# A change to a kernel

A Trainium2 kernel in raw Bass. Each change is traced through the code before it is run; then its result is given, and at the end why.

## The inputs

From the reference program:

~~~python
kernel_name = 'mk_gnn_resnorm_d2_gnn_r8_9e4f00'
~~~

The reference program's inputs, by name, type and shape:

~~~text
x: float32 [1250, 768]
src: int32 [20000]
dst: int32 [20000]
edge_weight1: float32 [20000, 1]
L0_gnn_W_ah: float32 [768, 768]
L0_gnn_b_ah: float32 [768]
L0_gnn_W0: float32 [768, 768]
L0_gnn_a_src0: float32 [4, 192]
L0_gnn_a_dst0: float32 [4, 192]
L0_gnn_b0: float32 [768]
L0_gnn_W1: float32 [768, 768]
L0_gnn_a_src1: float32 [4, 192]
L0_gnn_a_dst1: float32 [4, 192]
L0_gnn_b1: float32 [768]
L0_gnn_W2: float32 [768, 768]
L0_gnn_a_src2: float32 [4, 192]
L0_gnn_a_dst2: float32 [4, 192]
L0_gnn_b2: float32 [768]
L0_gnn_W_out: float32 [2304, 768]
L0_gnn_b_out: float32 [768]
L1_gnn_W1: float32 [768, 2048]
L1_gnn_a1_src: float32 [4, 512]
L1_gnn_a1_dst: float32 [4, 512]
L1_gnn_b1: float32 [2048]
L1_gnn_W2: float32 [2048, 768]
L1_gnn_a2_src: float32 [1, 768]
L1_gnn_a2_dst: float32 [1, 768]
L1_gnn_b2: float32 [768]
~~~

## The kernel

This version passes the check below. Parts that the changes do not touch are left out, as marked.

~~~python
import concourse.bass as bass
from concourse import mybir
from contextlib import ExitStack
F32 = mybir.dt.float32
F32R = mybir.dt.float32r
BF16 = mybir.dt.bfloat16
U16 = mybir.dt.uint16
I16 = mybir.dt.int16
I32 = mybir.dt.int32
ALU = mybir.AluOpType
ACT = mybir.ActivationFunctionType
AX = mybir.AxisListType
N = 1250
D = 768
E = 20000
T = 125
NT = N // T
KD = D // 128
RUN = 4
ER = E // (RUN * T)
# ... lines 21 to 26 stand in the diff
HC0 = C0 + 2
H1, C1 = 4, 512
HALF1 = C1 // 2
DH = N // 2
# ... lines 31 to 45 left out
        sb = lambda name, shape, dt: ctx.enter_context(nc.sbuf_tensor(f"{name}_{n}", shape, dt))
        pb = lambda name, shape: ctx.enter_context(nc.psum_tensor(f"{name}_{n}", shape, F32))
        sems = []
        def sem(name):
            sems.append(nc.alloc_semaphore(f"{name}_{n}"))
            return sems[-1]
# ... lines 52 to 68 left out
        self.eng, self.sem, self.n = eng, sem, 0
# ... lines 70 to 73 left out
def counts_and_x1(nc, core, src, dst, x, w_ah, b_ah, w_gat, a_gat):
    ident, CT, G, x1T = core.ident, core.CT, core.G, core.x1T
    BT = 2 * T
    NB = NT // 2
    CH = [(0, 418), (418, 416), (834, 416)]
    with ExitStack() as ctx:
        sb, pb, sem = core.tools(ctx)
        dst_ends = sb("dst_ends", [ER, 2], F32)
        edge_col = sb("edge_col", [T, 2, RUN, 2 * ER], F32)
        tile_lo = sb("tile_lo", [NT, 2], F32)
        tile_lo_i = sb("tile_lo_i", [NT, 1], I32)
        run_no_i = sb("run_no_i", [NT, ER], I32)
        meets = sb("meets", [NT, 3, ER], F32)
# ... lines 87 to 89 left out
        node_no = sb("node_no", [T, N], I16)
        src_hot = sb("src_hot", [T, RUN, N], BF16)
        dst_hot = sb("dst_hot", [T, RUN, T], BF16)
        BY_DVE = RUN // 2
# ... lines 94 to 99 stand in the diff
        count_row = sb("count_row", [T, N], F32)
        edge_f = count_row[0:ER, 0:2 * RUN * T].rearrange("p (a e) -> p a e", a=2)
        w_raw = core.G_room[:, NT - 3:NT, :].rearrange("p t n -> p (t n)")[:, 0:4 * D].bitcast(F32).rearrange("p (a d) -> p a d", a=2)
        w_hi = sb("w_hi", [128, KD, D], F32R)
        w_lo = sb("w_lo", [128, KD, D], F32R)
        bias = sb("bias_ah", [128, KD], F32)
        x_in = core.first_room[0:T, 0:2 * D].rearrange("p (a d) -> p a d", a=2)
        xT_hi = sb("xT_hi", [128, KD, BT], F32R)
        xT_lo = sb("xT_lo", [128, KD, BT], F32R)
        x1_f = sb("x1_f", [128, 2, 2 * BT], F32)
        edge_i = x1_f[0:ER].rearrange("p a n -> p (a n)")[:, 0:2 * RUN * T].bitcast(I32).rearrange("p (a e) -> p a e", a=2)
# ... lines 111 to 117 stand in the diff
        steps = sem("steps")
        edges_turned = sem("edges_turned")
        cols_ready = sem("cols_ready")
        ranges_ready = sem("ranges_ready")
# ... lines 122 to 126 left out
        one_set = sem("one_set")
# ... lines 128 to 130 left out
        row_staged = sem("row_staged")
        mask_done = sem("mask_done")
# ... lines 133 to 141 left out
        x1_hi_done = sem("x1_hi_done")
        x1_lo_done = sem("x1_lo_done")
        weighed = ScoreWeights(nc, sb, sem, "wa0_by", 1, PAIR, 3, CONVS * H0 // 2 * KD, KD, 2, room=core.first_room[:, 2 * D:])
# ... lines 145 to 152 stand in the diff
                if k >= 2:
                    sp.wait_ge(w_split, 2 * (k - 1))
                sp.dma_start(w_raw[:, k % 2, :], w_ah[k * 128:(k + 1) * 128, :]).then_inc(w_in[k % 2], 16)
            for b in range(1, NB):
# ... lines 157 to 159 left out
        def _(pool):
            pool.iota(node_no[:], [[1, N]], base=0, channel_multiplier=0).then_inc(consts, 1)
            pool.iota(tile_lo_i[:], [[0, 1]], base=0, channel_multiplier=T).then_inc(consts, 1)
            pool.iota(run_no_i[:], [[1, ER]], base=0, channel_multiplier=0).then_inc(consts, 1)
# ... lines 164 to 167 left out
            for m in (band, ident_b, zeros_b):
                pool.memset(m[:], 0.0).then_inc(consts, 1)
            pool.wait_ge(consts, 6)
            pool.affine_select(out=ident_b[:], in_=ident_b[:], compare_op=ALU.not_equal, fill=1.0, base=0,
                               pattern=[[-1, T]], channel_multiplier=1).then_inc(consts, 1)
# ... lines 173 to 178 stand in the diff
                pool.wait_ge(w_split, 2 * k + 1)
                pool.tensor_tensor(w_lo[:, k, :], w_raw[:, k % 2, :], w_hi[:, k, :].bitcast(F32),
                                   ALU.subtract).then_inc(w_split, 1)
            weighed.loads(pool, lambda n: w_gat[n // KD, n % KD * 128:(n % KD + 1) * 128, :].rearrange("p (u c) -> p u c", u=1),
                          lambda g: a_gat[g:g + 1].rearrange("o a c -> o (a c)").broadcast_to([128, 2 * PAIR]))
        @block.vector
# ... lines 185 to 200 stand in the diff
            step(v.scalar_tensor_tensor(meets[:, 1, :], run_no_i[:], float(-ER), meets[:, 0, :], ALU.add, ALU.mult))
            step(v.scalar_tensor_tensor(meets[:, 2, :], run_no_i[:], 1.0, meets[:, 0, :], ALU.add, ALU.mult))
            step(v.tensor_reduce(out=range_f[:, 2:3], in_=meets[:, 1, :], axis=AX.X, op=ALU.min))
# ... lines 204 to 217 stand in the diff
                        at = bass.ds(first + j, 1)
                        hot = v.tensor_scalar(src_hot[:, h, :], node_no[:], edge_col[:, 0, h, at], None, ALU.is_equal)
                        if h < BY_DVE:
# ... lines 221 to 230 stand in the diff
            def rest_of_x(b, g):
                dve.wait_ge(xhi_done, b * 3 + (g + 1))
                v.tensor_tensor(xT_lo[:, 2 * g:2 * g + 2, :],
                                p_x[:, g % 2, 0:2 * BT].rearrange("p (k n) -> p k n", k=2),
                                xT_hi[:, 2 * g:2 * g + 2, :].bitcast(F32), ALU.subtract).then_inc(xlo_done, 1)
            def rest_of_x1(b, g):
                dve.wait_ge(x1_hi_done, b * 3 + (g + 1))
                at = bass.ds(b * BT, BT)
# ... lines 239 to 265 stand in the diff
                first = act.value_load(range_i[0:1, 0, bass.ds(t, 1)], min_val=0, max_val=ER - 1)
                count = act.value_load(range_i[0:1, 1, bass.ds(t, 1)], min_val=1, max_val=ER)
                before = act.value_load(range_i[0:1, 2, bass.ds(t, 1)], min_val=0, max_val=ER * NT)
                with act.Fori(0, count) as j:
                    at = bass.ds(first + j, 1)
                    for h in range(BY_ACT):
                        act.wait_ge(dst_ready, (before + j) * BY_ACT + (h + 1))
                        nc.scalar.activation(apart[:, h, :], node_no[:, bass.ds(t * T, T)], ACT.Square,
                                             bias=edge_col[:, 1, BY_DVE + h, at], scale=-1.0).then_inc(dst_apart, 1)
                    for h in range(BY_ACT):
                        act.wait_ge(dst_apart, (before + j) * BY_ACT + (h + 1))
                        act.wait_ge(hot_free, (before + j) * RUN + (BY_DVE + h + 1))
                        nc.scalar.activation(dst_hot[:, BY_DVE + h, :], apart[:, h, :], ACT.Relu, bias=one_col[:], scale=-1.0).then_inc(dst_ready, 1)
            def stage_row(t):
                act.wait_ge(counted, t + 1)
                act.wait_ge(mask_done, t + 1)
                act.wait_ge(row_turned, t * 3 + 1)
# ... lines 283 to 288 stand in the diff
                    act.wait_ge(row_turned, t * 3 + (i + 2))
                    nc.scalar.activation(CT[:, 4 * i:4 * i + k, bass.ds(t * T, T)],
                                         p_turn[0:T, i, 0:k * T].rearrange("p (k q) -> p k q", q=T),
                                         ACT.Copy).then_inc(ct_done, 1)
            def round_x(b, g):
                act.wait_ge(x_turned, b * 3 + (g + 1))
                nc.scalar.activation(xT_hi[:, 2 * g:2 * g + 2, :],
                                     p_x[:, g % 2, 0:2 * BT].rearrange("p (k n) -> p k n", k=2),
                                     ACT.Copy).then_inc(xhi_done, 1)
            def keep_x1(b, g):
# ... lines 299 to 305 left out
                for m in range(2):
                    last = nc.scalar.activation(x1_f[:, g % 2, m * BT:(m + 1) * BT], p_x[:, (g + 1) % 2, m * BT:(m + 1) * BT],
                                                ACT.Relu, bias=bias[:, 2 * g + m:2 * g + m + 1])
                last.then_inc(x1_relu, 1)
                act.wait_ge(x1_relu, b * 3 + (g + 1))
                nc.scalar.activation(x1T[0][:, 2 * g:2 * g + 2, bass.ds(b * BT, BT)],
                                     x1_f[:, g % 2, :].rearrange("p (k n) -> p k n", k=2),
                                     ACT.Copy).then_inc(x1_hi_done, 1)
            round_x(0, 0)
            round_x(0, 1)
            for b in range(NB):
# ... lines 317 to 322 stand in the diff
                stage_row(b * 2 + 1)
                keep_x1(b, 1)
                keep_x1(b, 2)
# ... lines 326 to 331 stand in the diff
        def _(pe):
# ... lines 333 to 344 stand in the diff
            for a in range(2):
                nc.tensor.matmul(p_turn[0:1, 2, a * NT:(a + 1) * NT], range_f[:, a:a + 1], ident[0:NT, 0:NT], start=True, stop=True)
            nc.tensor.matmul(p_turn[0:1, 2, 2 * NT:3 * NT], range_f[:, 1:2], later[:], start=True, stop=True).then_inc(ranges_turned, 1)
            nc.tensor.sem_inc(hot_free, RUN)
            nc.tensor.sem_inc(row_turned, 1)
            nc.tensor.sem_inc(ct_done, 1)
            def count(t):
                count_ = pe.value_load(range_i[0:1, 1, bass.ds(t, 1)], min_val=1, max_val=ER)
                before = pe.value_load(range_i[0:1, 2, bass.ds(t, 1)], min_val=0, max_val=ER * NT)
                for i, (a, w) in enumerate(CH):
                    nc.tensor.matmul(p_count[:, i, 0:w], ident_b[:], band[:, bass.ds(t * -T + (N - T + a), w)],
                                     start=True, stop=False, skip_group_check=True)
                with pe.Fori(0, count_) as j:
                    for h in range(RUN):
                        pe.wait_ge(hot_ready, (before + j) * RUN + (h + 1))
                        if h >= BY_DVE:
                            pe.wait_ge(dst_ready, (before + j) * BY_ACT + (h - BY_DVE + 1 + BY_ACT))
                        for i, (a, w) in enumerate(CH):
                            last = nc.tensor.matmul(p_count[:, i, 0:w], dst_hot[:, h, :], src_hot[:, h, a:a + w],
                                                    start=False, stop=False, skip_group_check=True)
                        last.then_inc(hot_free, 1)
                nc.tensor.matmul(p_count[:, 0, 0:2], zeros_b[:], src_hot[:, 0, 0:2], start=False, stop=True,
                                 skip_group_check=True).then_inc(counted, 1)
            def turn_row(t):
                pe.wait_ge(row_staged, t + 1)
                pe.wait_ge(ct_done, t * 3 + 1)
                for i in range(3):
                    for k in range(4 if i < 2 else 2):
                        q = 4 * i + k
                        last = nc.tensor.transpose(p_turn[0:T, i, k * T:k * T + T], count_row[:, q * T:q * T + T],
                                                   ident[0:T, 0:T])
                    last.then_inc(row_turned, 1)
            def turn_x(b, g):
# ... lines 378 to 386 left out
                for k in (2 * g, 2 * g + 1):
                    for i in range(2):
                        last = nc.tensor.transpose(p_x[:, g % 2, (k % 2) * BT + i * T:(k % 2) * BT + (i + 1) * T],
                                                   x_in[:, i, k * 128:(k + 1) * 128], ident[0:T, 0:T])
# ... lines 391 to 441 left out
class ScoreWeights:
    def __init__(self, nc, sb, sem, name, units, width, ring, chunks, per_vector, heads, slots=2, room=None):
# ... lines 444 to 472 left out
    def reduce(self, dve, n, out):
# ... lines 474 to 477 left out
        for j in range(self.heads):
            for kind in range(2):
# ... lines 480 to 483 left out
                self.nc.vector.tensor_tensor_reduce(out=self.junk[:, i % 2], in0=self.w[:, n % self.ring, :, cols],
                                                    in1=self.a[:, g % self.slots, :, kind, cols], scale=1.0, scalar=0.0,
                                                    op0=ALU.mult, op1=ALU.add, accum_out=out(kind, j)).then_inc(self.summed, 1)
def project(nc, core, xT, w, wa, h_rows, score_rows, width, col_src, u_col, v_col):
# ... lines 488 to 493 left out
    HG = 4
    GROUPS = heads // HG
    CH = [(0, 418), (418, 416), (834, 416)]
    ident, G = core.ident, core.G
    with ExitStack() as ctx:
        sb, pb, sem = core.tools(ctx)
# ... lines 500 to 510 left out
        most = sb("most", [T, HG, NT], F32)
# ... lines 512 to 527 left out
        maxed = sem("maxed")
# ... lines 529 to 544 left out
        def _(sp):
            def load_w(i):
                for u in range(2):
                    q = i * 2 + u
                    wait_apart(sp, split_done, q + 1)
                    sp.dma_start(w_raw[:, u, :, :], w[bass.ds(q, 1)].rearrange("o (k p) c -> p (o k) c", p=128)).then_inc(w_in[u], 16)
# ... lines 551 to 558 left out
            def store(i, heads_to_load):
                for u in range(2):
                    if i == iters - 1 and u:
                        load_first_head()
                    for part_no in range(2):
# ... lines 564 to 568 left out
                        if j < heads_to_load:
                            wait_apart(sp, maxed, i * (HG * NT) + ((j + 1) * NT + 2))
# ... lines 571 to 592 left out
        def _(pool):
# ... lines 594 to 598 left out
            for i in range(iters):
                for u in range(2):
                    pool.wait_ge(hi_done, i * 2 + (u + 1))
                    pool.tensor_tensor(w_lo[:, u, :, :], w_raw[:, u, :, :],
                                       w_hi[:, u, :, :].bitcast(F32), ALU.subtract).then_inc(split_done, 1)
        @block.vector
        def _(dve):
            v = nc.vector
            v.sem_inc(maxed, 2)
# ... lines 608 to 610 left out
            v.tensor_tensor(wa_lo[:], wa_flat, wa_hi[:].bitcast(F32), ALU.subtract).then_inc(wa_split, 1)
# ... lines 612 to 615 left out
            v.tensor_scalar(col_src[1][:, 0:heads, :], score[:, 0], SLOPE, None, ALU.mult)
            def maxima(q):
                for h in range(HG):
                    wait_apart(dve, row_in[h % 2], q * 64 + 32 * (h // 2 + 1))
# ... lines 620 to 626 stand in the diff
                dve.wait_ge(max_steps, q * 4 + 1)
                dve.wait_ge(maxed, q * (HG * NT) + (HG * NT + 2))
                v.tensor_tensor(tmp[:], most[:], dst_now[:], ALU.add).then_inc(max_steps, 1)
                dve.wait_ge(max_steps, q * 4 + 2)
                v.scalar_tensor_tensor(tmp2[:], tmp[:], SLOPE, tmp[:], ALU.mult, ALU.max).then_inc(max_steps, 1)
                dve.wait_ge(max_steps, q * 4 + 3)
                v.tensor_tensor(u_col[:, hs, :], dst_now[:], tmp2[:], ALU.subtract)
                v.scalar_tensor_tensor(v_col[:, hs, :], dst_now[:], SLOPE, tmp2[:], ALU.mult, ALU.subtract).then_inc(max_steps, 1)
# ... lines 635 to 639 left out
        def _(act):
# ... lines 641 to 644 left out
            for q in range(2):
                act.wait_ge(w_in[q], 16)
                a.activation(w_hi[:, q, :, :], w_raw[:, q, :, :], ACT.Copy).then_inc(hi_done, 1)
            act.wait_ge(rows_summed, 1)
            for b, (at, n) in enumerate(CH):
                last = a.activation(rows[:, at:at + n], p_r[:, b, 0:n], ACT.Copy)
# ... lines 651 to 658 left out
            def round_w(q):
                if q < 2 * iters:
                    act.wait_ge(w_in[q % 2], q // 2 * 16 + 16)
                    act.wait_ge(h_summed, (q + 1) * NT)
                    a.activation(w_hi[:, q % 2, :, :], w_raw[:, q % 2, :, :], ACT.Copy).then_inc(hi_done, 1)
            for i in range(iters):
                for u in range(2):
                    for t in range(NT):
                        if t == 2 and i + u:
                            round_w(2 * i + u + 1)
                        if (i, u, t) == (iters - 1, 0, 4):
                            act.wait_ge(first_turned, 1)
                            a.activation(turned_first[:], p_s[0:HG * NT, 0:2 * T].rearrange("p (a q) -> p a q", a=2), ACT.Copy).then_inc(first_kept, 1)
# ... lines 672 to 677 left out
                        a.activation(h_out[:, t // NH, t % NH, :, 0:cw],
                                     p_h[:, (u * NT + t) % 4, 0:width].rearrange("p (g c) -> p g c", g=per),
                                     ACT.Copy).then_inc(h_kept, 1)
            for kind in range(2):
                act.wait_ge(uv_turned, kind + 1)
                a.activation(turned_uv[:, kind, :], p_s[0:heads * NT, 0:T], ACT.Copy).then_inc(uv_kept, 1)
        @block.tensor
        def _(pe):
# ... lines 686 to 716 left out
            for kind, col in enumerate((u_col, v_col)):
                if kind:
                    pe.wait_ge(uv_kept, kind)
                nc.tensor.transpose(p_s[0:heads * NT, 0:T], col[:, 0:heads, :].rearrange("p h t -> p (h t)"),
                                    ident[0:T, 0:T]).then_inc(uv_turned, 1)
def aggregate_layer0(nc, core, h_rows, col_src, bias, turned_rows, w2, a2, w_out):
    ident, CT = core.ident, core.CT
# ... lines 724 to 728 left out
    RING = 4
    with ExitStack() as ctx:
        sb, pb, sem = core.tools(ctx)
# ... lines 732 to 770 left out
        def _(sp):
            sp.dma_start(b_col[:], bias).then_inc(bias_in, 16)
# ... lines 773 to 803 left out
        def _(act):
# ... lines 805 to 820 left out
            def keep(i, c):
                act.wait_ge(turned, i * CW + (c + 1 + CW))
                wait_apart(act, stored[c], i * 16 + 16)
                for b, k in ((0, 4), (1, 4), (2, 2)):
                    last = a.activation(out_f[:, c, 4 * b * T:(4 * b + k) * T], p_t[:, b, 0:k * T], ACT.Relu,
                                        bias=b_col[:, bass.ds(i, 1), c])
                last.then_inc(out_ready, 1)
            def body(i, first):
                for g in range(STEPS):
# ... lines 830 to 836 left out
                    for kind in range(2):
                        last = a.activation(e[:, g % RING, kind, :], uv[hh][:, kind, :], ACT.Exp,
                                            bias=col_src[kind][:, bass.ds(i * 2 + hh, 1), s])
# ... lines 840 to 921 left out
def project_layer1(nc, core, xT, x2_rows, w, wa, h_rows, score_rows, col_src, u_col, v_col):
    ident, G = core.ident, core.G
# ... lines 924 to 933 left out
    with ExitStack() as ctx:
        sb, pb, sem = core.tools(ctx)
# ... lines 936 to 946 left out
        most = sb("most", [T, heads, NT], F32)
# ... lines 948 to 967 left out
        maxed = sem("maxed")
# ... lines 969 to 985 left out
        def _(sp):
# ... lines 987 to 990 left out
            def load_row(h):
                if h >= 2:
                    sp.wait_ge(maxed, (h - 1) * NT)
# ... lines 994 to 1023 left out
        def _(pool):
            for q in range(1, UNITS):
# ... lines 1026 to 1028 left out
                pool.tensor_tensor(w_lo[:, q % 2, :, 0:HALF1], unit(q), w_hi[:, q % 2, :, 0:HALF1].bitcast(F32), ALU.subtract).then_inc(w_split, 1)
        @block.scalar
        def _(act):
            a = nc.scalar
            def round_w(q):
# ... lines 1034 to 1036 left out
                a.activation(w_hi[:, q % 2, :, 0:HALF1], unit(q), ACT.Copy).then_inc(w_rounded, 1)
            def round_x(i):
                t = SEQ[i]
                for j, (k, ks) in enumerate(TURNS):
                    m = 2 * i + j
                    act.wait_ge(x_turned, m + 1)
                    a.activation(xT[0][:, k:k + ks, t * T:(t + 1) * T],
                                 p_r[:, m % 3, 0:ks * T].rearrange("p (k q) -> p k q", q=T), ACT.Copy).then_inc(x_rounded, 1)
            def spread_rows():
                act.wait_ge(rows_turned, 1)
                a.activation(rows[:], p_s[0:heads * NT, 0:T], ACT.Copy).then_inc(rows_kept, 1)
# ... lines 1048 to 1056 left out
            for n in range(TILES):
# ... lines 1058 to 1068 left out
                a.activation(h_out[:, t // NH, t % NH, 0, :], p_h[:, n % 4, 0:HALF1], ACT.Copy).then_inc(h_rounded, 1)
                if n == UV_AT + 5:
                    act.wait_ge(uv_turned, 1)
                    a.activation(turned_uv[:], p_s[0:heads * NT, 0:2 * T].rearrange("p (a q) -> p a q", a=2), ACT.Copy).then_inc(uv_kept, 1)
# ... lines 1073 to 1076 left out
        def _(dve):
# ... lines 1078 to 1081 left out
            v.tensor_tensor(wa_lo, wa_flat, wa_hi.bitcast(F32), ALU.subtract).then_inc(wa_split, 1)
            def rest_of_x(i):
                t = SEQ[i]
                for j, (k, ks) in enumerate(TURNS):
                    m = 2 * i + j
                    at = slice(t * T, (t + 1) * T)
                    dve.wait_ge(x_rounded, m + 1)
                    v.tensor_tensor(xT[1][:, k:k + ks, at], p_r[:, m % 3, 0:ks * T].rearrange("p (k q) -> p k q", q=T),
                                    xT[0][:, k:k + ks, at].bitcast(F32), ALU.subtract).then_inc(x_split, 1)
            def spread_scores():
                dve.wait_ge(score_kept, NT)
                v.tensor_copy(col_src[0][:, 0:heads, :], score[:, 0])
                v.tensor_scalar(col_src[1][:, 0:heads, :], score[:, 0], SLOPE, None, ALU.mult)
            def maximum(m):
                h, t = divmod(m, NT)
                if m == 0:
                    dve.wait_ge(mask_in, 32)
                if t == 0:
                    dve.wait_ge(row_in[h % 2], 32 * (h // 2 + 1))
# ... lines 1101 to 1107 stand in the diff
                dve.wait_ge(max_steps, 1)
                v.scalar_tensor_tensor(tmp2[:], tmp[:], SLOPE, tmp[:], ALU.mult, ALU.max).then_inc(max_steps, 1)
                dve.wait_ge(max_steps, 2)
                v.tensor_tensor(u_col[:, 0:heads, :], score[:, 1], tmp2[:], ALU.subtract)
                v.scalar_tensor_tensor(v_col[:, 0:heads, :], score[:, 1], SLOPE, tmp2[:], ALU.mult, ALU.subtract).then_inc(max_steps, 1)
            for i in range(TURNED_FIRST):
                rest_of_x(i)
                if i == 0:
                    dve.wait_ge(w_rounded, 1)
                    v.tensor_tensor(w_lo[:, 0, :, 0:HALF1], unit(0), w_hi[:, 0, :, 0:HALF1].bitcast(F32), ALU.subtract).then_inc(w_split, 1)
            for n in range(TILES):
                q, i = divmod(n, NT)
                t = SEQ[i]
                if n + TURNED_FIRST < NT:
                    rest_of_x(n + TURNED_FIRST)
# ... lines 1123 to 1128 left out
                v.tensor_tensor(h_out[:, t // NH, t % NH, 1, :], p_h[:, n % 4, 0:HALF1],
                                h_out[:, t // NH, t % NH, 0, :].bitcast(F32), ALU.subtract).then_inc(h_split, 1)
# ... lines 1131 to 1135 left out
        def _(pe):
            def turn_x(i):
                if i >= X2_KEPT:
                    pe.wait_ge(x_loaded[i - X2_KEPT], 32)
                for j, (k, ks) in enumerate(TURNS):
# ... lines 1141 to 1143 left out
                    for c in range(ks):
                        last = nc.tensor.transpose(p_r[:, m % 3, c * T:(c + 1) * T],
                                                   x2_tile(i)[:, (k + c) * 128:(k + c + 1) * 128], ident[0:T, 0:T])
                    last.then_inc(x_turned, 1)
            def turn_scores():
                pe.wait_ge(score_kept, NT)
                nc.tensor.transpose(p_s[0:heads * NT, 0:T], score[:, 0].rearrange("p h t -> p (h t)"), ident[0:T, 0:T]).then_inc(rows_turned, 1)
# ... lines 1151 to 1180 left out
def aggregate_layer1(nc, core, h_rows, col_src, bias, turned_rows, w_next):
    CT = core.CT
# ... lines 1183 to 1188 left out
    RING = 6
    PER = CW + 1
    with ExitStack() as ctx:
        sb, pb, sem = core.tools(ctx)
# ... lines 1193 to 1230 left out
        def _(sp):
# ... lines 1232 to 1248 left out
            sp.dma_start(b_col[:], bias).then_inc(bias_in, 16)
# ... lines 1250 to 1270 left out
        def _(act):
            a = nc.scalar
            act.wait_ge(ones_set, 1)
            a.activation(ones[:], ones_f[:], ACT.Copy).then_inc(ones_set, 1)
            act.wait_ge(bias_in, 16)
            a.activation(b_minus[:], b_col[:], ACT.Copy, scale=-1.0).then_inc(bias_in, 16)
            act.wait_ge(bias_in, 32)
            def round_p(g):
# ... lines 1279 to 1282 left out
                a.activation(p_hi[:, g % RING, 0:w], e[:, g % RING, 0, 0:w], ACT.Copy).then_inc(p_hi_ready, 1)
            def elu_exp(n, c):
# ... lines 1285 to 1291 left out
                a.activation(o, z[:, n % 2, c, 0:w], ACT.Relu, bias=b_minus[:, i, c:c + 1], scale=-1.0).then_inc(elu_low, 1)
                act.wait_ge(elu_low, k)
                a.activation(o, o, ACT.Exp, scale=-1.0).then_inc(elu_exped, 1)
                act.wait_ge(elu_exped, k)
                a.activation(o, o, ACT.Copy, bias=-1.0).then_inc(elu_less, 1)
            for g in range(STEPS_ALL):
# ... lines 1298 to 1307 left out
                for kind in range(2):
                    last = a.activation(e[:, g % RING, kind, 0:w], uv[i % 2][:, kind, at:at + w], ACT.Exp,
                                        bias=col_src[kind][:, i, s:s + 1])
# ... lines 1311 to 1373 left out
        def _(pe):
            pe.wait_ge(ones_set, 2)
            def bank_is_free(n, c):
                before = n * PER + c - 8
# ... lines 1378 to 1421 left out
def project_out_layer0(nc, core, turned_rows, w, x, bias, x2_rows, w1, a1):
    KH = KO // 2
    CW = D // 2
    SLOTS = X2_KEPT
# ... lines 1426 to 1428 left out
    with ExitStack() as ctx:
        sb, pb, sem = core.tools(ctx)
# ... lines 1431 to 1512 left out
        def _(act):
# ... lines 1514 to 1523 left out
            def normalization(t):
# ... lines 1525 to 1527 left out
                a.activation(y[:, t % SLOTS, :], y[:, t % SLOTS, :], ACT.Identity, scale=better[:, t:t + 1],
                             bias=shift[:, t:t + 1]).then_inc(normed, 1)
# ... lines 1530 to 1546 left out
        def _(dve):
# ... lines 1548 to 1554 left out
            def leave(t):
                now = y[:, t % SLOTS, :]
# ... lines 1557 to 1577 left out
                v.tensor_tensor(tmp[:, col], inv[:, col], inv[:, col], ALU.mult).then_inc(ln_steps, 1)
                dve.wait_ge(ln_steps, 5 * t + 2)
                v.scalar_tensor_tensor(tmp[:, col], tmp[:, col], -0.5, var[:, col], ALU.mult, ALU.mult).then_inc(ln_steps, 1)
                dve.wait_ge(ln_steps, 5 * t + 3)
                v.scalar_tensor_tensor(better[:, col], tmp[:, col], 1.5, inv[:, col], ALU.add, ALU.mult).then_inc(ln_steps, 1)
                dve.wait_ge(ln_steps, 5 * t + 4)
                v.scalar_tensor_tensor(shift[:, col], moments[:, t, 0:1], -1.0, better[:, col], ALU.mult, ALU.mult).then_inc(ln_steps, 1)
# ... lines 1585 to 1621 left out
def project_out_layer1(nc, core, turned_rows, w, out_rows, bias, wa2, score_rows, col_src, uv_next):
    ident, G = core.ident, core.G
# ... lines 1624 to 1627 left out
    ALL = len(PIECES)
    LAST = [PIECES.index((t, 1)) for t in range(NT)]
    with ExitStack() as ctx:
        sb, pb, sem = core.tools(ctx)
# ... lines 1632 to 1646 left out
        most = sb("most2", [T, NT], F32)
# ... lines 1648 to 1656 left out
        maxed = sem("maxed2")
# ... lines 1658 to 1708 left out
        def _(act):
            a = nc.scalar
            def round_w(half, part):
# ... lines 1712 to 1717 left out
                a.activation(w_hi[:, part * KP:(part + 1) * KP, 0:CW], raw(part), ACT.Copy).then_inc(w_rounded, 1)
            def round_f(m):
# ... lines 1720 to 1724 left out
                a.activation(f_hi[:, m % 2], f_raw[:, m % 2], ACT.Copy).then_inc(f_hi_done, 1)
            for half in range(2):
                first = half * ALL
                round_f(first)
                for part in range(0, 4):
                    round_w(half, part)
                round_f(first + 1)
                for part in range(4, 6):
                    round_w(half, part)
                round_f(first + 2)
                for part in range(6, 8):
                    round_w(half, part)
                for n in range(3, ALL):
                    round_f(first + n)
        @block.vector
        def _(dve):
            v = nc.vector
            step = Chain(dve, wa_steps)
            step(v.tensor_copy(w_hi[:, :, CW:], wa2[:]))
            step(v.tensor_tensor(w_lo[:, :, CW:], wa2[:], w_hi[:, :, CW:].bitcast(F32), ALU.subtract))
            def rest_of_f(m):
                dve.wait_ge(f_hi_done, m + 1)
                v.tensor_tensor(f_lo[:, m % 2], f_raw[:, m % 2], f_hi[:, m % 2].bitcast(F32), ALU.subtract).then_inc(f_lo_done, 1)
            def rest_of_w(half, part):
                ks = slice(part * KP, (part + 1) * KP)
                dve.wait_ge(w_rounded, half * PARTS + part + 1)
                v.tensor_tensor(w_lo[:, ks, 0:CW], raw(part), w_hi[:, ks, 0:CW].bitcast(F32), ALU.subtract).then_inc(w_split, 1)
            def leave(half, t):
# ... lines 1753 to 1756 left out
                v.tensor_tensor(out_rows[:, t, cols], p_y[:, t % 2, 0:CW], b_row[:, cols], ALU.add)
# ... lines 1758 to 1761 left out
            def maximum(t):
                if t == 0:
                    dve.wait_ge(row_in, 32)
# ... lines 1765 to 1771 stand in the diff
                step(v.tensor_tensor(tmp[:], most[:], score[:, 1], ALU.add))
                step(v.scalar_tensor_tensor(tmp2[:], tmp[:], SLOPE, tmp[:], ALU.mult, ALU.max))
                v.tensor_tensor(uv[:, 0], score[:, 1], tmp2[:], ALU.subtract)
                step(v.scalar_tensor_tensor(uv[:, 1], score[:, 1], SLOPE, tmp2[:], ALU.mult, ALU.subtract))
            def beside(half, t):
                if half == 0:
                    return
                if t == 1:
                    dve.wait_ge(y_left, NT)
                    v.tensor_copy(col_src[0][:, 0, :], score[:, 0])
                    v.tensor_scalar(col_src[1][:, 0, :], score[:, 0], SLOPE, None, ALU.mult)
# ... lines 1783 to 1794 left out
            for half in range(2):
                first = half * ALL
                for part in range(2, 4):
                    rest_of_w(half, part)
                rest_of_f(first + 1)
                for part in range(4, 6):
                    rest_of_w(half, part)
                rest_of_f(first + 2)
                for part in range(6, 8):
                    rest_of_w(half, part)
                rest_of_f(first + 3)
# ... lines 1806 to 1818 left out
        def _(pe):
            pe.wait_ge(wa_steps, 2)
            for m in range(2 * ALL):
# ... lines 1822 to 1834 left out
                if half and n == 3:
                    nc.tensor.transpose(p_s[0:2 * NT, 0:T], score[:].rearrange("p a t -> p (a t)"), ident[0:T, 0:T]).then_inc(turned_done, 1)
                if half and n == 2 * 7 + 1:
                    pe.wait_ge(steps, 3)
                    pe.wait_ge(turned_kept, 1)
                    nc.tensor.transpose(p_s[0:2 * NT, 0:T], uv[:].rearrange("p a t -> p (a t)"), ident[0:T, 0:T]).then_inc(turned_done, 1)
def aggregate_last(nc, core, h2, uv, col_src, x2_rows, out):
    CT = core.CT
    PIECE = D // 3
    STEPS = 2 * NT
    RING = 4
# ... lines 1846 to 1851 left out
    with ExitStack() as ctx:
        sb, pb, sem = core.tools(ctx)
# ... lines 1854 to 1906 left out
        def _(act):
            a = nc.scalar
            def round_p(g):
# ... lines 1910 to 1912 left out
                a.activation(p_hi[:, g % NT, :], e[:, g % RING, 0, :], ACT.Copy).then_inc(p_hi_ready, 1)
            for g in range(STEPS):
                part, s = divmod(g, NT)
                if part == 0:
                    a.activation(h_hi[:, s, :], h2[:, s, :], ACT.Copy).then_inc(h_hi_done, 1)
                if g >= RING:
                    act.wait_ge(p_split, g - RING + 1)
                for kind in range(2):
                    last = a.activation(e[:, g % RING, kind, :], uv[:, kind, part * DH:(part + 1) * DH], ACT.Exp,
                                        bias=col_src[kind][:, 0, s:s + 1])
# ... lines 1923 to 1927 left out
            for q, group in enumerate(GROUPS):
# ... lines 1929 to 1932 left out
                for t in group:
                    low = 0 if n < SPLIT_FROM else D // 2
                    a.activation(y2[:, t, low:], y2[:, t, low:], ACT.Identity, scale=better[:, t:t + 1],
                                 bias=shift[:, t:t + 1]).then_inc(normed, 1)
                    n += 1
        @block.vector
        def _(dve):
            v = nc.vector
            v.memset(ones[:], 1.0).then_inc(ones_set, 1)
            def rest_of_h(s):
                dve.wait_ge(h_hi_done, s + 1)
                v.tensor_tensor(h_lo[:, s, :], h2[:, s, :], h_hi[:, s, :].bitcast(F32), ALU.subtract).then_inc(h_split, 1)
            def rest_of_p(g):
                dve.wait_ge(p_hi_ready, g + 1)
                v.tensor_tensor(p_lo[:, g % NT, :], e[:, g % RING, 0, :], p_hi[:, g % NT, :].bitcast(F32),
                                ALU.subtract).then_inc(p_split, 1)
            def add(g):
# ... lines 1950 to 1952 left out
                before = e[:, (g - 1) % RING, 0, :] if s == 1 else acc[:, part, :]
# ... lines 1954 to 1956 left out
                v.tensor_tensor(acc[:, part, :], before, e[:, g % RING, 0, :], ALU.add).then_inc(added, 1)
# ... lines 1958 to 2080 left out
        sb, _, sem = core.tools(ctx)
        core.ident = sb("ident", [128, 128], F32)
# ... lines 2083 to 2086 left out
        core.G_room = sb("G", [128, NT, N], BF16)
        core.G = core.G_room[0:T]
# ... lines 2089 to 2161 left out
~~~

## The check

Each version is built for the chip and then run in the instruction-level simulator with its race detector on. The run must end, and the outputs must be finite and agree with the reference within bounds. A version can fail by a data race, a semaphore race, a deadlock, NaN or inf, wrong values, a read of memory that it has not written, or a refusal by the build. The simulator fills memory that was never written with NaN and refuses most reads of bytes that still belong to an earlier tile.

## Change 1, to the kernel above

~~~diff
--- before.py
+++ after.py
@@ -21,6 +21,7 @@
 SLOPE = 0.2
 EPS = 1e-5
 NO_EDGE = -3e38
+EDGE_GAP = 3e38
 H0, C0 = 4, 192
 CONVS = 3
 PAIR = 2 * C0
@@ -94,6 +95,7 @@
         BY_ACT = RUN - BY_DVE
         apart = sb("dst_apart", [T, BY_ACT, T], BF16)
         one_col = sb("one_col", [T, 1], F32)
+        gap_col = sb("gap_col", [T, 1], F32)
         band = sb("band", [T, 2 * N - T], BF16)
         ident_b = sb("ident_b", [T, T], BF16)
         zeros_b = sb("zeros_b", [T, T], BF16)
@@ -111,7 +113,10 @@
         p_count = pb("p_count", [T, 3, 512])
         p_turn = pb("p_turn", [128, 3, 512])
         p_x = pb("p_x", [128, 2, 512])
-        edges_in = sem("edges_in")
+        dst_in = sem("dst_in")
+        src_in = sem("src_in")
+        src_kept = sem("src_kept")
+        ends_turned = sem("ends_turned")
         w_in = [sem(f"w_in{i}") for i in range(2)]
         bias_in = sem("bias_in")
         consts = sem("consts")
@@ -145,8 +150,8 @@
         block = ctx.enter_context(nc.Block())
         @block.sync
         def _(sp):
-            sp.dma_start(edge_i[:, 0, :], src.rearrange("(p e) -> p e", e=RUN * T)).then_inc(edges_in, 16)
-            sp.dma_start(edge_i[:, 1, :], dst.rearrange("(p e) -> p e", e=RUN * T)).then_inc(edges_in, 16)
+            sp.dma_start(edge_i[:, 1, :], dst.rearrange("(p e) -> p e", e=RUN * T)).then_inc(dst_in, 16)
+            sp.dma_start(edge_i[:, 0, :], src.rearrange("(p e) -> p e", e=RUN * T)).then_inc(src_in, 16)
             dma_in_two(sp, x_in, rows_of(x)[:, 0:2, :], x_loaded)
             sp.dma_start(bias[:], b_ah).then_inc(bias_in, 16)
             for k in range(KD):
@@ -173,6 +178,7 @@
             pool.affine_select(out=band[:], in_=band[:], compare_op=ALU.not_equal, fill=1.0, base=N - T,
                                pattern=[[-1, 2 * N - T]], channel_multiplier=1).then_inc(consts, 1)
             pool.memset(one_col[:], 1.0).then_inc(one_set, 1)
+            pool.memset(gap_col[:], EDGE_GAP).then_inc(one_set, 1)
             for k in range(KD):
                 pool.wait_ge(w_in[k % 2], 16 * (k // 2 + 1))
                 pool.tensor_copy(w_hi[:, k, :], w_raw[:, k % 2, :]).then_inc(w_split, 1)
@@ -185,16 +191,14 @@
         def _(dve):
             v = nc.vector
             step = Chain(dve, steps)
-            dve.wait_ge(edges_in, 32)
-            step(v.tensor_copy(edge_f, edge_i))
+            dve.wait_ge(dst_in, 16)
+            step(v.tensor_copy(edge_f[:, 1, :], edge_i[:, 1, :]))
             step(v.tensor_reduce(out=dst_ends[:, 0:1], in_=edge_f[:, 1, :], axis=AX.X, op=ALU.min))
             step(v.tensor_reduce(out=dst_ends[:, 1:2], in_=edge_f[:, 1, :], axis=AX.X, op=ALU.max))
-            dve.wait_ge(edges_turned, 1)
-            v.tensor_copy(edge_col[:, :, :, 0:ER],
-                          p_turn[0:T, 0, 0:2 * RUN * ER].rearrange("p (a b c) -> p a b c", a=2, b=RUN)).then_inc(cols_ready, 1)
             dve.wait_ge(consts, 3)
             step(v.tensor_copy(tile_lo[:, 0:1], tile_lo_i[:]))
             step(v.tensor_scalar(tile_lo[:, 1:2], tile_lo[:, 0:1], float(T), None, ALU.add))
+            dve.wait_ge(ends_turned, 1)
             least, most = (p_turn[0:NT, 1, a * ER:(a + 1) * ER] for a in range(2))
             step(v.tensor_scalar(meets[:, 0, :], most, tile_lo[:, 0:1], None, ALU.is_ge))
             step(v.scalar_tensor_tensor(meets[:, 0, :], least, tile_lo[:, 1:2], meets[:, 0, :], ALU.is_lt, ALU.mult))
@@ -204,14 +208,19 @@
             step(v.tensor_reduce(out=range_f[:, 3:4], in_=meets[:, 2, :], axis=AX.X, op=ALU.max))
             step(v.tensor_scalar(range_f[:, 0:1], range_f[:, 2:3], float(ER), float(ER - 1), ALU.add, ALU.min))
             v.tensor_scalar(range_f[:, 1:2], range_f[:, 3:4], range_f[:, 0:1], 1.0, ALU.subtract, ALU.max).then_inc(ranges_found, 1)
+            dve.wait_ge(edges_turned, 1)
+            v.tensor_copy(edge_col[:, :, :, 0:ER],
+                          p_turn[0:T, 0, 0:2 * RUN * ER].rearrange("p (a b c) -> p a b c", a=2, b=RUN)).then_inc(cols_ready, 1)
             dve.wait_ge(ranges_turned, 1)
             v.tensor_copy(range_i[:], p_turn[0:1, 2, 0:3 * NT].rearrange("p (a n) -> p a n", a=3)).then_inc(ranges_ready, 1)
             dve.wait_ge(ranges_ready, 1)
             dve.wait_ge(cols_ready, 1)
-            def one_hots(t):
+            def registers(t):
                 first = dve.value_load(range_i[0:1, 0, bass.ds(t, 1)], min_val=0, max_val=ER - 1)
                 count = dve.value_load(range_i[0:1, 1, bass.ds(t, 1)], min_val=1, max_val=ER)
                 before = dve.value_load(range_i[0:1, 2, bass.ds(t, 1)], min_val=0, max_val=ER * NT)
+                return first, count, before
+            def one_hots(t, first, count, before):
                 with dve.Fori(0, count) as j:
                     for h in range(RUN):
                         dve.wait_ge(hot_free, (before + j) * RUN + (h + 1))
@@ -221,10 +230,6 @@
                             hot = v.tensor_scalar(dst_hot[:, h, :], node_no[:, bass.ds(t * T, T)], edge_col[:, 1, h, at],
                                                   None, ALU.is_equal)
                         hot.then_inc(hot_ready, 1)
-            def mask(t):
-                dve.wait_ge(row_staged, t + 1)
-                v.tensor_scalar(G[:, bass.ds(t, 1), :], count_row[:].rearrange("p (o n) -> p o n", o=1),
-                                0.0, NO_EDGE, ALU.is_equal, ALU.mult).then_inc(mask_done, 1)
             def score_weights(t):
                 for n in range(weighed.chunks * t // NT, weighed.chunks * (t + 1) // NT):
                     weighed.reduce(dve, n, lambda kind, j: core.wa0[:, n % KD, kind, n // KD * 2 + j:n // KD * 2 + j + 1])
@@ -239,27 +244,31 @@
                 v.tensor_tensor(x1T[1][:, 2 * g:2 * g + 2, at],
                                 x1_f[:, g % 2, :].rearrange("p (k n) -> p k n", k=2),
                                 x1T[0][:, 2 * g:2 * g + 2, at].bitcast(F32), ALU.subtract).then_inc(x1_lo_done, 1)
-            rest_of_x(0, 0)
+            now = registers(0)
             for b in range(NB):
-                one_hots(b * 2)
-                rest_of_x(b, 1)
-                rest_of_x(b, 2)
+                one_hots(2 * b, *now)
+                now = registers(2 * b + 1)
+                for g in range(3):
+                    rest_of_x(b, g)
+                if b:
+                    rest_of_x1(b - 1, 1)
+                    rest_of_x1(b - 1, 2)
                 score_weights(2 * b)
-                mask(b * 2)
+                one_hots(2 * b + 1, *now)
+                if b + 1 < NB:
+                    now = registers(2 * b + 2)
                 rest_of_x1(b, 0)
-                one_hots(b * 2 + 1)
                 score_weights(2 * b + 1)
-                mask(b * 2 + 1)
-                rest_of_x1(b, 1)
-                rest_of_x1(b, 2)
-                if b + 1 < NB:
-                    rest_of_x(b + 1, 0)
+            rest_of_x1(NB - 1, 1)
+            rest_of_x1(NB - 1, 2)
         @block.scalar
         def _(act):
             nc.scalar.sem_inc(mask_done, 1)
+            act.wait_ge(src_in, 16)
+            nc.scalar.activation(edge_f[:, 0, :], edge_i[:, 0, :], ACT.Copy).then_inc(src_kept, 1)
             act.wait_ge(bias_in, 16)
             nc.scalar.sem_inc(dst_ready, BY_ACT)
-            act.wait_ge(one_set, 1)
+            act.wait_ge(one_set, 2)
             act.wait_ge(cols_ready, 1)
             act.wait_ge(ranges_ready, 1)
             def dst_hots(t):
@@ -283,6 +292,9 @@
                 for i, (a, w) in enumerate(CH):
                     last = nc.scalar.activation(count_row[:, a:a + w], p_count[:, i, 0:w], ACT.Copy)
                 last.then_inc(row_staged, 1)
+            def mask(t):
+                act.wait_ge(row_staged, t + 1)
+                nc.scalar.activation(G[:, t, :], count_row[:], ACT.Relu, bias=gap_col[:], scale=-EDGE_GAP).then_inc(mask_done, 1)
             def keep_turned(t):
                 for i in range(3):
                     k = 4 if i < 2 else 2
@@ -317,6 +329,7 @@
                 dst_hots(b * 2)
                 round_x(b, 2)
                 stage_row(b * 2)
+                mask(b * 2)
                 keep_x1(b, 0)
                 keep_turned(b * 2)
                 dst_hots(b * 2 + 1)
@@ -326,6 +339,7 @@
                 if b + 1 < NB:
                     round_x(b + 1, 0)
                 keep_turned(b * 2 + 1)
+                mask(b * 2 + 1)
                 if b + 1 < NB:
                     round_x(b + 1, 1)
         @block.tensor
@@ -333,12 +347,14 @@
             pe.wait_ge(core.ident_ready, 2)
             pe.wait_ge(steps, 3)
             for a in range(2):
-                for h in range(RUN):
-                    nc.tensor.transpose(p_turn[0:T, 0, (RUN * a + h) * ER:(RUN * a + h + 1) * ER],
-                                        edge_f[:, a, h * T:h * T + T], ident[0:ER, 0:ER])
-            for a in range(2):
                 last = nc.tensor.transpose(p_turn[:, 1, a * ER:(a + 1) * ER],
                                            dst_ends[:, a:a + 1].broadcast_to([ER, 128]), ident[0:ER, 0:ER])
+            last.then_inc(ends_turned, 1)
+            pe.wait_ge(src_kept, 1)
+            for a in range(2):
+                for h in range(RUN):
+                    last = nc.tensor.transpose(p_turn[0:T, 0, (RUN * a + h) * ER:(RUN * a + h + 1) * ER],
+                                               edge_f[:, a, h * T:h * T + T], ident[0:ER, 0:ER])
             last.then_inc(edges_turned, 1)
             pe.wait_ge(later_ready, 2)
             pe.wait_ge(ranges_found, 1)
@@ -620,7 +636,7 @@
                     for t in range(NT):
                         wait_apart(dve, maxed, q * (HG * NT) + (h * NT + t + 1))
                         v.tensor_tensor_reduce(out=junk[:, t % 2, :], in0=src_row[:, h % 2, :], in1=G[:, t, :], scale=1.0,
-                                               scalar=NO_EDGE, op0=ALU.add, op1=ALU.max,
+                                               scalar=NO_EDGE, op0=ALU.subtract, op1=ALU.max,
                                                accum_out=most[:, h, t:t + 1]).then_inc(maxed, 1)
                 hs = bass.ds(q * HG, HG)
                 v.tensor_copy(dst_now[:], score[:, 1, hs, :]).then_inc(max_steps, 1)
@@ -1101,7 +1117,7 @@
                 if m >= 2:
                     dve.wait_ge(maxed, m - 1)
                 v.tensor_tensor_reduce(out=junk[:, m % 2, :], in0=src_row[:, h % 2, :], in1=G[:, t, :], scale=1.0,
-                                       scalar=NO_EDGE, op0=ALU.add, op1=ALU.max, accum_out=most[:, h, t:t + 1]).then_inc(maxed, 1)
+                                       scalar=NO_EDGE, op0=ALU.subtract, op1=ALU.max, accum_out=most[:, h, t:t + 1]).then_inc(maxed, 1)
             def spread():
                 dve.wait_ge(maxed, heads * NT)
                 v.tensor_tensor(tmp[:], most[:], score[:, 1], ALU.add).then_inc(max_steps, 1)
@@ -1765,7 +1781,7 @@
                 if t >= 2:
                     dve.wait_ge(maxed, t - 1)
                 v.tensor_tensor_reduce(out=junk_b[:, t % 2, :], in0=src_row, in1=G[:, t, :], scale=1.0, scalar=NO_EDGE,
-                                       op0=ALU.add, op1=ALU.max, accum_out=most[:, t:t + 1]).then_inc(maxed, 1)
+                                       op0=ALU.subtract, op1=ALU.max, accum_out=most[:, t:t + 1]).then_inc(maxed, 1)
             def spread_maxima():
                 step = Chain(dve, steps)
                 dve.wait_ge(maxed, NT)
~~~

### Trace

1. Hunks in order.
 - `EDGE_GAP`: constant added.
 - `gap_col` [T,1] F32: added.
 - Semaphores: `edges_in` goes; `dst_in`, `src_in`, `src_kept`, `ends_turned` come.
 - SP: one semaphore per edge load, dst first.
 - Pool: memset of `gap_col`, `one_set` reaches 2.
 - DVE setup: converts only the dst half, waits `ends_turned`, copies `edge_col` later.
 - DVE: `registers` split from `one_hots`; `mask` removed; loop reordered.
 - ACT: converts the src half, waits `one_set` 2, gains `mask(t)`.
 - PE: end transposes (bank 1 of `p_turn`) now precede edge transposes (bank 0).
 - Three maxima: `ALU.add` becomes `ALU.subtract`.

2. Edge loads. `dst_in` 16 gates `edge_f[:, 1, :]`, and `src_in` 16 gates the ACT copy of `edge_f[:, 0, :]`. The halves are disjoint. Each semaphore carries one DMA, so 16 means all data landed. PE waits `steps` 3 (copy, min, max: three steps) before the end transposes, and `src_kept` 1 before the edge transposes. Both halves are written before they are read. Node numbers below 1250 are exact in ScalarE's fp32.

3. PSUM `p_turn`. After `ends_turned`, DVE reads bank 1 while PE writes bank 0. Then DVE reads bank 0 after `edges_turned` while PE may write bank 2, after `ranges_found`. Can PE return to bank 0 or 1 too early? `turn_row(0)` needs `row_staged` 1, hence `counted` 1, hence hots that DVE makes after all those reads. No two engines share a bank there.

4. Setup cycle? DVE waits `ends_turned`, which needs only `ident_ready` 2 and `steps` 3. PE then waits `src_kept`, which ACT gives before any other wait except `src_in`. DVE gives `ranges_found` before waiting `edges_turned`. The chain ends.

5. Mask values. Count 0 gives Relu(3e38) = 3e38, which is finite in bf16. Count 1 gives 0. Count 2 gives -6e38 + 3e38 and count 3 an even lower value, perhaps -inf before Relu, and Relu gives 0. The maxima compute `src_row - G`, so non-edges stay near -3e38 as before. `scalar=NO_EDGE` is still the start value of the max. All three printed readers change sign. `gap_col` is written by Pool before `one_set` 2, and ACT waits for 2.

6. `mask_done`. ACT seeds 1, and `stage_row(t)` waits t + 1. For t=0 that is 1. For t=2, masks 0 and 1 give 3. For t=9, masks 0..8 give 10. In ACT order `mask(2b+1)` comes after `keep_turned(2b+1)` but before `stage_row(2b+2)`. There is no cycle, and `count_row` is not overwritten under the mask's read.

7. `w_raw` lies in G tiles 7 to 9, and `mask(7)` is now on ACT. By then ACT has passed `keep_x1(0, 0)`, whose products need the split weights. The matmul waits are in lines left out, so this leans on data flow. It is the same dependence through which any correct x1 product must pass.

8. The removed DVE mask took the wait `dve.wait_ge(row_staged, t + 1)` with it. What else did it order? `row_staged` t+1 comes from `stage_row(t)`, which waits `counted` t + 1, which is incremented by the closing matmul of `count(t)`:
 `nc.tensor.matmul(p_count[:, 0, 0:2], zeros_b[:], src_hot[:, 0, 0:2], start=False, stop=True, ...).then_inc(counted, 1)`.
 That matmul reads `src_hot` slot 0. The DVE write of slot 0 for tile t+1 used to follow `mask(t)`, hence followed that read.

9. Does `hot_free` now cover the closing read? Initially it holds RUN = 4. Suppose tile 1 ends with iteration J-1, so `before` of tile 2 is J. DVE's first hot of tile 2 waits `hot_free >= 4J + 1`. The semaphore equals 4 plus the hots consumed, so the wait passes at 4J-3 consumed, which is index 4(J-1), slot 0 of the last iteration. PE then still has h=1, 2, 3 and, after the loop, the closing matmul. With J=10: the wait is for 41, met after 37 hots, while the closing matmul follows hot 40 and increments only `counted`. The credit for slot 0 is given before its last reader.

10. Does another DVE wait between the two hot loops order it? Odd to even, b=0: after `one_hots(1)` come `registers(2)`, `rest_of_x1(0, 0)`, `score_weights(1)`, then `one_hots(2)`. `rest_of_x1(0, 0)` waits `x1_hi_done` 1, given by `keep_x1(0, 0)`. ACT issues that before `dst_hots(1)` and `stage_row(1)`, so it cannot imply `counted` 2. `registers` reads only `range_i`. `score_weights` depends on loaded weights and its own `summed`; the waits in lines 474 to 483 are not all printed, but its operands are DMA data, not `p_count`. The own hots of tile 1 tell DVE nothing of PE's closing instruction. Nothing shown orders the read against the write.

11. Even to odd, b=0: `rest_of_x(0, 2)` needs `x_turned` 3 from PE. Whether `turn_x(0, 2)` stands after `count(0)` lies in lines left out. This pair may be covered; the pairs 1→2, 3→4, 5→6 and 7→8 are not.

12. Could values be hurt? The closing matmul multiplies by `zeros_b`, and both old and new hots are finite, so the sum is unchanged. The harm is an unordered access on `src_hot[:, 0, 0:2]`, not wrong numbers.

13. Possible cycle from the reorder: `rest_of_x(b, 0)` now follows `one_hots(2b)`. If PE turned the third group, which reuses bank 0 of `p_x`, before `count(2b)`, it would block. The PE schedule is left out. ACT places `round_x(b, 2)` after `dst_hots(b * 2)`, which suits a turn after the count. For `x1_f`, `keep_x1(b, 0)` reuses slot 0 of (b-1, 2); DVE splits that after `rest_of_x(b, 2)`, whose rounding ACT issues before `keep_x1(b, 0)`. That one closes.

14. Weighing. Arithmetic, setup order and `mask_done` hold. The removed `row_staged` wait was a printed edge from the closing matmul to the next tile's slot 0 hot, and the `hot_free` threshold is met four PE steps too early. The missing order exists on every schedule, while the `p_x` cycle rests on unseen lines. The race detector is expected to report DVE's write of `src_hot[:, 0, :]` against PE's closing read.

Verdict before the run: it fails with a data race (chance of passing: 14 in 100).

### Result

The version produced NaN or inf.

~~~text
NonfiniteError: dt.float32@count_row_3_set:[[1250, 125], [1, 1250]]_scaled_and_biased has 10 nonfinite elements, 0.0063999999999999994%
~~~

## Trying a fix

The message names `count_row`, scaled and biased: 10 of its 125 × 1250 = 156250 elements, or 0.0064 per cent, are nonfinite before `Relu` can clamp them. The new line in `mask(t)` forms `-EDGE_GAP * count + gap_col`. With 3e38, a count of 2 gives a product of -6e38, beyond fp32's 3.4e38; a larger count overflows too. Step 5 saw a possible infinity but took `Relu` to excuse it. The line at fault is `EDGE_GAP = 3e38`. The repair needs a gap that finite counts cannot overflow, yet one that dwarfs every score; 1e30 does both and serves scale and bias together. The run stopped at this value check, so the `src_hot` race of steps 8 to 10 remains: the closing matmul should read the constant `band` instead.

~~~diff
--- before.py
+++ after.py
@@ -22,5 +22,5 @@
 EPS = 1e-5
 NO_EDGE = -3e38
-EDGE_GAP = 3e38
+EDGE_GAP = 1e30
 H0, C0 = 4, 192
 CONVS = 3
@@ -380,5 +380,5 @@
                                                     start=False, stop=False, skip_group_check=True)
                         last.then_inc(hot_free, 1)
-                nc.tensor.matmul(p_count[:, 0, 0:2], zeros_b[:], src_hot[:, 0, 0:2], start=False, stop=True,
+                nc.tensor.matmul(p_count[:, 0, 0:2], zeros_b[:], band[:, 0:2], start=False, stop=True,
                                  skip_group_check=True).then_inc(counted, 1)
             def turn_row(t):
~~~

Even a count of 20001 gives about -2e34, so scale and bias stay finite. Non-edges sit near -1e30, and the diagonal from `band` gives every row an edge, so the maxima hold. The closing matmul still adds zero, but reads finite data that is never rewritten, so early `hot_free` credit no longer matters. The remaining risk is the reordered DVE loop against PE's left-out `p_x` schedule, likely sound because ACT rounds the third group after the hots. Chance of passing: 83 in 100.

The patched version passed the check.

The run confirms that a gap of 1e30 removes the nonfinite value and that the check accepts the whole program; it was not run on a chip. The patch cures the overflow. It gives up only the non-edge level near -3e38, which is now near -1e30. The `band[:, 0:2]` hunk was not run alone, so it proves nothing about the race: that the race "remains" was the trace's argument, not a finding of the run.

## Why change 1 failed

The check fails a nonfinite intermediate, whatever `Relu` makes of it. Before the change, DVE's `ALU.is_equal, ALU.mult` scaled only 0 or 1, so no count reached a large constant. By the Trainium skill's ScalarE page a chip fuses multiply and add with one rounding: count 2 stays finite and only 3 or more overflows, so harm to a chip is unclear, and none for count 2.

The trace in hindsight. Step 5 went wrong. It wrote "Count 2 gives -6e38 + 3e38 and count 3 an even lower value, perhaps -inf before Relu, and Relu gives 0", and closed there. It assumed that only the output of Relu matters, and wrote the product down without comparing it with the fp32 limit. The check fails a version for "NaN or inf", and the message shows that this covers the scaled and biased value inside the activation. Nothing printed limits a count to 1. The message does not give the counts of the ten elements, so it does not show whether a count of 2 overflowed in the simulator or only a count of 3 or more.

Steps 8 to 12 and 14 argue a race on `src_hot[:, 0, 0:2]`. The printed waits support it, but the failing run names no race, so it neither confirms nor refutes it. The patched version lacks that read, so its pass does not settle it either. Step 14 is false where it says that the arithmetic holds, and it ranked the race first, although repeated edges are enough for the overflow.

To carry over. When a mask moves into an activation's scale and bias with large constants, compute the product and the sum for every count that can occur, repeated edges and the added diagonal included, before the function is applied.
